# Edge-pass matmul operands padded to 128 partitions: weights, hidden features, edge features, type one-hots and relation tables, with their presets and loads

A Trainium2 kernel in raw Bass, reviewed for correctness before it was run.

## The reference

~~~python
import numpy as np
import jax
import jax.numpy as jnp
def _softmax(x, axis=-1):
    return jax.nn.softmax(x, axis=axis)
def _gelu(x):
    return jax.nn.gelu(x, approximate=True)
def _silu(x):
    return jax.nn.silu(x)
def _sigmoid(x):
    return jax.nn.sigmoid(x)
def _layernorm(x, axis=-1, eps=1e-05):
    m = jnp.mean(x, axis=axis, keepdims=True)
    v = jnp.var(x, axis=axis, keepdims=True)
    return (x - m) / jnp.sqrt(v + eps)
def _scatter_add(tgt, idx, src, axis=0):
    return tgt.at[idx].add(src)
def _segment_sum(src, seg, n):
    return jax.ops.segment_sum(src, seg, n)
kernel_name = 'mk_gnn_resnorm_d2_gnn_r8_b03b77'
def setup_inputs(seed: int=0):
    np.random.seed(seed)
    _w = jnp.asarray
    def _rec_inputs():
        import jax
        import jax.numpy as jnp
        _gk = jax.random.key(seed)
        x = 8.953e-05 + 1 * jax.random.normal(jax.random.fold_in(_gk, 1), (12500, 16), jnp.float32)
        src = jax.random.randint(jax.random.fold_in(_gk, 2), (400000,), 0, 12500, jnp.int32)
        dst = jnp.minimum((12500 * jax.random.uniform(jax.random.fold_in(_gk, 3), (400000,)) ** 2.0).astype(jnp.int32), 99999)
        _o = jnp.argsort(dst, stable=True)
        src = src[_o]
        dst = dst[_o]
        edge_attr_16 = -0.00010739 + 0.99994 * jax.random.normal(jax.random.fold_in(_gk, 12), (400000, 16), jnp.float32)
        edge_attr_3 = -1.09012e-05 + 0.99985 * jax.random.normal(jax.random.fold_in(_gk, 13), (400000, 3), jnp.float32)
        edge_attr_48 = -3.69585e-06 + 0.999911 * jax.random.normal(jax.random.fold_in(_gk, 14), (400000, 48), jnp.float32)
        edge_type_90 = jax.random.randint(jax.random.fold_in(_gk, 16), (400000,), 0, 90, jnp.int32)
        return (x, src, dst, edge_attr_16, edge_attr_3, edge_attr_48, edge_type_90)
    x, src, dst, edge_attr_16, edge_attr_3, edge_attr_48, edge_type_90 = _rec_inputs()
    def _L0_gnn_setup():
        import jax, jax.numpy as jnp
        import numpy as np
        NS, NV = (16, 4)
        EPS = 1e-05
        N_NODES, N_EDGES = (5000, 50000)
        def _bn_scalar(x, g, b):
            m = x.mean(0)
            v = ((x - m) ** 2).mean(0)
            return (x - m) / jnp.sqrt(v + EPS) * g + b
        def _seg_mean(x, idx, n):
            s = jax.ops.segment_sum(x, idx, num_segments=n)
            c = jax.ops.segment_sum(jnp.ones((idx.shape[0],), x.dtype), idx, num_segments=n)
            return s / jnp.maximum(c, 1.0)[:, None]
        def _edge_weights(edge_attr, w1, b1, w2, b2):
            h = jax.nn.relu(edge_attr @ w1 + b1)
            return h @ w2 + b2
        def _forward(node_attr, edge_attr, edge_vec, fc0_w1, fc0_b1, fc0_w2, fc0_b2, fc1_w1, fc1_b1, fc1_w2, fc1_b2, bn0_gs, bn0_bs, bn0_gv, bn1_gs, bn1_bs, edge_index):
            N = node_attr.shape[0]
            E = edge_attr.shape[0]
            src, dst = (edge_index[0], edge_index[1])
            rhat = edge_vec / (jnp.linalg.norm(edge_vec, axis=-1, keepdims=True) + 1e-12)
            sh1 = rhat * float(np.sqrt(3.0))
            w = _edge_weights(edge_attr, fc0_w1, fc0_b1, fc0_w2, fc0_b2)
            wa = w[:, :NS * NS].reshape(E, NS, NS)
            wb = w[:, NS * NS:].reshape(E, NS, NV)
            x = node_attr[dst]
            inv = float(1.0 / np.sqrt(NS))
            msg_s = jnp.einsum('ei,eij->ej', x, wa) * inv
            msg_v = jnp.einsum('ei,eij,ec->ejc', x, wb, sh1) * inv
            msg = jnp.concatenate([msg_s, msg_v.reshape(E, NV * 3)], axis=-1)
            out = _seg_mean(msg, src, N)
            s0 = _bn_scalar(out[:, :NS], bn0_gs, bn0_bs)
            v0 = out[:, NS:].reshape(N, NV, 3)
            vn = jnp.sqrt((v0 ** 2).mean(axis=(0, 2)) + EPS)
            v0 = v0 / vn[None, :, None] * bn0_gv[None, :, None]
            w = _edge_weights(edge_attr, fc1_w1, fc1_b1, fc1_w2, fc1_b2)
            wa = w[:, :NS * NS].reshape(E, NS, NS)
            wb = w[:, NS * NS:].reshape(E, NV, NS)
            s = s0[dst]
            v = v0[dst]
            path_a = jnp.einsum('ei,eij->ej', s, wa)
            path_b = jnp.einsum('eic,ec,eij->ej', v, sh1, wb) * float(1.0 / np.sqrt(3.0))
            msg = (path_a + path_b) * float(1.0 / np.sqrt(NS + NV))
            node1 = _seg_mean(msg, src, N)
            return _bn_scalar(node1, bn1_gs, bn1_bs)
        key = jax.random.key(seed)
        ks = jax.random.split(key, 8)
        d = 3 * NS
        wn = NS * NS + NS * NV
        g = lambda k, shape, sc: jax.random.normal(k, shape, jnp.float32) * sc
        return {'node_attr': g(ks[0], (N_NODES, NS), 1.0), 'edge_attr': g(ks[1], (N_EDGES, d), 1.0), 'edge_vec': g(ks[2], (N_EDGES, 3), 1.0), 'fc0_w1': g(ks[3], (d, d), d ** (-0.5)), 'fc0_b1': jnp.zeros((d,), jnp.float32), 'fc0_w2': g(ks[4], (d, wn), d ** (-0.5)), 'fc0_b2': jnp.zeros((wn,), jnp.float32), 'fc1_w1': g(ks[5], (d, d), d ** (-0.5)), 'fc1_b1': jnp.zeros((d,), jnp.float32), 'fc1_w2': g(ks[6], (d, wn), d ** (-0.5)), 'fc1_b2': jnp.zeros((wn,), jnp.float32), 'bn0_gs': jnp.ones((NS,), jnp.float32), 'bn0_bs': jnp.zeros((NS,), jnp.float32), 'bn0_gv': jnp.ones((NV,), jnp.float32), 'bn1_gs': jnp.ones((NS,), jnp.float32), 'bn1_bs': jnp.zeros((NS,), jnp.float32), 'edge_index': jax.random.randint(ks[7], (2, N_EDGES), 0, N_NODES)}
    _L0_gnn_all = _L0_gnn_setup()
    _L0_gnn_in = {k: v for k, v in _L0_gnn_all.items() if k in ('fc0_w1', 'fc0_b1', 'fc0_w2', 'fc0_b2', 'fc1_w1', 'fc1_b1', 'fc1_w2', 'fc1_b2', 'bn0_gs', 'bn0_bs', 'bn0_gv', 'bn1_gs', 'bn1_bs')}
    del _L0_gnn_all
    def _L1_gnn_setup():
        import jax, jax.numpy as jnp
        import numpy as np
        N, E, IN, OUT, R, B = (6250, 100000, 16, 16, 90, 30)
        key = jax.random.key(seed)
        ks = jax.random.split(key, 9)
        h = jax.random.normal(ks[0], (N, IN), dtype=jnp.float32)
        he = jax.random.normal(ks[1], (E, IN), dtype=jnp.float32)
        Ws = jax.random.normal(ks[2], (OUT, IN), dtype=jnp.float32) * 0.1
        Wa = jax.random.normal(ks[3], (1, 3 * OUT), dtype=jnp.float32) * 0.1
        weight = jax.random.normal(ks[4], (B, IN, OUT), dtype=jnp.float32) * 0.1
        w_comp = jax.random.normal(ks[5], (R, B), dtype=jnp.float32) * 0.1
        src = jax.random.randint(ks[6], (E,), 0, N)
        dst = jax.random.randint(ks[7], (E,), 0, N)
        rel_type = jax.random.randint(ks[8], (E,), 0, R)
        return {'h': h, 'he': he, 'Ws': Ws, 'Wa': Wa, 'weight': weight, 'w_comp': w_comp, 'src': src, 'dst': dst, 'rel_type': rel_type}
    _L1_gnn_all = _L1_gnn_setup()
    _L1_gnn_in = {k: v for k, v in _L1_gnn_all.items() if k in ('Ws', 'Wa', 'weight', 'w_comp')}
    del _L1_gnn_all
    return {'x': x, 'src': src, 'dst': dst, 'edge_attr_16': edge_attr_16, 'edge_attr_3': edge_attr_3, 'edge_attr_48': edge_attr_48, 'edge_type_90': edge_type_90, 'L0_gnn_fc0_w1': _L0_gnn_in['fc0_w1'], 'L0_gnn_fc0_b1': _L0_gnn_in['fc0_b1'], 'L0_gnn_fc0_w2': _L0_gnn_in['fc0_w2'], 'L0_gnn_fc0_b2': _L0_gnn_in['fc0_b2'], 'L0_gnn_fc1_w1': _L0_gnn_in['fc1_w1'], 'L0_gnn_fc1_b1': _L0_gnn_in['fc1_b1'], 'L0_gnn_fc1_w2': _L0_gnn_in['fc1_w2'], 'L0_gnn_fc1_b2': _L0_gnn_in['fc1_b2'], 'L0_gnn_bn0_gs': _L0_gnn_in['bn0_gs'], 'L0_gnn_bn0_bs': _L0_gnn_in['bn0_bs'], 'L0_gnn_bn0_gv': _L0_gnn_in['bn0_gv'], 'L0_gnn_bn1_gs': _L0_gnn_in['bn1_gs'], 'L0_gnn_bn1_bs': _L0_gnn_in['bn1_bs'], 'L1_gnn_Ws': _L1_gnn_in['Ws'], 'L1_gnn_Wa': _L1_gnn_in['Wa'], 'L1_gnn_weight': _L1_gnn_in['weight'], 'L1_gnn_w_comp': _L1_gnn_in['w_comp']}
def reference(x, src, dst, edge_attr_16, edge_attr_3, edge_attr_48, edge_type_90, L0_gnn_fc0_w1, L0_gnn_fc0_b1, L0_gnn_fc0_w2, L0_gnn_fc0_b2, L0_gnn_fc1_w1, L0_gnn_fc1_b1, L0_gnn_fc1_w2, L0_gnn_fc1_b2, L0_gnn_bn0_gs, L0_gnn_bn0_bs, L0_gnn_bn0_gv, L0_gnn_bn1_gs, L0_gnn_bn1_bs, L1_gnn_Ws, L1_gnn_Wa, L1_gnn_weight, L1_gnn_w_comp):
    import jax
    import jax.numpy as jnp
    def _L0_gnn_ref(node_attr, edge_attr, edge_vec, fc0_w1, fc0_b1, fc0_w2, fc0_b2, fc1_w1, fc1_b1, fc1_w2, fc1_b2, bn0_gs, bn0_bs, bn0_gv, bn1_gs, bn1_bs, edge_index):
        import jax, jax.numpy as jnp
        import numpy as np
        NS, NV = (16, 4)
        EPS = 1e-05
        N_NODES, N_EDGES = (5000, 50000)
        def _bn_scalar(x, g, b):
            m = x.mean(0)
            v = ((x - m) ** 2).mean(0)
            return (x - m) / jnp.sqrt(v + EPS) * g + b
        def _seg_mean(x, idx, n):
            s = jax.ops.segment_sum(x, idx, num_segments=n)
            c = jax.ops.segment_sum(jnp.ones((idx.shape[0],), x.dtype), idx, num_segments=n)
            return s / jnp.maximum(c, 1.0)[:, None]
        def _edge_weights(edge_attr, w1, b1, w2, b2):
            h = jax.nn.relu(edge_attr @ w1 + b1)
            return h @ w2 + b2
        def _forward(node_attr, edge_attr, edge_vec, fc0_w1, fc0_b1, fc0_w2, fc0_b2, fc1_w1, fc1_b1, fc1_w2, fc1_b2, bn0_gs, bn0_bs, bn0_gv, bn1_gs, bn1_bs, edge_index):
            N = node_attr.shape[0]
            E = edge_attr.shape[0]
            src, dst = (edge_index[0], edge_index[1])
            rhat = edge_vec / (jnp.linalg.norm(edge_vec, axis=-1, keepdims=True) + 1e-12)
            sh1 = rhat * float(np.sqrt(3.0))
            w = _edge_weights(edge_attr, fc0_w1, fc0_b1, fc0_w2, fc0_b2)
            wa = w[:, :NS * NS].reshape(E, NS, NS)
            wb = w[:, NS * NS:].reshape(E, NS, NV)
            x = node_attr[dst]
            inv = float(1.0 / np.sqrt(NS))
            msg_s = jnp.einsum('ei,eij->ej', x, wa) * inv
            msg_v = jnp.einsum('ei,eij,ec->ejc', x, wb, sh1) * inv
            msg = jnp.concatenate([msg_s, msg_v.reshape(E, NV * 3)], axis=-1)
            out = _seg_mean(msg, src, N)
            s0 = _bn_scalar(out[:, :NS], bn0_gs, bn0_bs)
            v0 = out[:, NS:].reshape(N, NV, 3)
            vn = jnp.sqrt((v0 ** 2).mean(axis=(0, 2)) + EPS)
            v0 = v0 / vn[None, :, None] * bn0_gv[None, :, None]
            w = _edge_weights(edge_attr, fc1_w1, fc1_b1, fc1_w2, fc1_b2)
            wa = w[:, :NS * NS].reshape(E, NS, NS)
            wb = w[:, NS * NS:].reshape(E, NV, NS)
            s = s0[dst]
            v = v0[dst]
            path_a = jnp.einsum('ei,eij->ej', s, wa)
            path_b = jnp.einsum('eic,ec,eij->ej', v, sh1, wb) * float(1.0 / np.sqrt(3.0))
            msg = (path_a + path_b) * float(1.0 / np.sqrt(NS + NV))
            node1 = _seg_mean(msg, src, N)
            return _bn_scalar(node1, bn1_gs, bn1_bs)
        return _forward(node_attr, edge_attr, edge_vec, fc0_w1, fc0_b1, fc0_w2, fc0_b2, fc1_w1, fc1_b1, fc1_w2, fc1_b2, bn0_gs, bn0_bs, bn0_gv, bn1_gs, bn1_bs, edge_index)
    def _L1_gnn_ref(h, he, Ws, Wa, weight, w_comp, src, dst, rel_type):
        import jax, jax.numpy as jnp
        import numpy as np
        N, E, IN, OUT, R, B = (6250, 100000, 16, 16, 90, 30)
        n_nodes, in_dim = h.shape
        num_bases, _, out_dim = weight.shape
        num_rels = w_comp.shape[0]
        V = weight.reshape(in_dim, num_bases, out_dim)
        W_rel = jnp.matmul(w_comp, V).reshape(num_rels, in_dim, out_dim)
        h_src = h[src]
        z_src = h_src @ Ws.T
        z_dst = h[dst] @ Ws.T
        z_e = he @ Ws.T
        e = jnp.concatenate([z_src, z_e, z_dst], axis=1) @ Wa.T
        msg = jnp.einsum('ei,eio->eo', h_src, W_rel[rel_type]) * e
        h_out = jax.ops.segment_sum(msg, dst, num_segments=n_nodes)
        return h_out
    edge_index = jnp.stack([src, dst])
    x = _layernorm(x + _L0_gnn_ref(x, edge_attr_48, edge_attr_3, L0_gnn_fc0_w1, L0_gnn_fc0_b1, L0_gnn_fc0_w2, L0_gnn_fc0_b2, L0_gnn_fc1_w1, L0_gnn_fc1_b1, L0_gnn_fc1_w2, L0_gnn_fc1_b2, L0_gnn_bn0_gs, L0_gnn_bn0_bs, L0_gnn_bn0_gv, L0_gnn_bn1_gs, L0_gnn_bn1_bs, edge_index), axis=-1)
    x = _layernorm(x + _L1_gnn_ref(x, edge_attr_16, L1_gnn_Ws, L1_gnn_Wa, L1_gnn_weight, L1_gnn_w_comp, src, dst, edge_type_90), axis=-1)
    return x
_drawn_inputs = setup_inputs
def setup_inputs(seed=0):
    import zlib
    import numpy as np
    out = dict(_drawn_inputs(seed))
    spreads = {'L0_gnn_fc0_b1': (0.0, 0.1),
     'L0_gnn_fc0_b2': (0.0, 0.1),
     'L0_gnn_fc1_b1': (0.0, 0.1),
     'L0_gnn_fc1_b2': (0.0, 0.1),
     'L0_gnn_bn0_gs': (1.0, 0.2),
     'L0_gnn_bn0_bs': (0.0, 0.1),
     'L0_gnn_bn0_gv': (1.0, 0.2),
     'L0_gnn_bn1_gs': (1.0, 0.2),
     'L0_gnn_bn1_bs': (0.0, 0.1)}
    factors = {}
    for name, (base, spread) in spreads.items():
        noise = np.random.default_rng([zlib.crc32(name.encode()), seed]).standard_normal(out[name].shape)
        drawn = base * np.exp(spread * noise) if base else spread * noise
        out[name] = jnp.asarray(drawn.astype(out[name].dtype))
    for name, factor in factors.items():
        out[name] = (out[name] * factor).astype(out[name].dtype)
    return out
~~~

## The kernel before

This version passed the check below.

Parts that the change does not touch are left out, as marked.

~~~python
from contextlib import ExitStack
import concourse.bass as bass
from concourse import mybir
FP32 = mybir.dt.float32
BF16 = mybir.dt.bfloat16
U16 = mybir.dt.uint16
I32 = mybir.dt.int32
ALU = mybir.AluOpType
ACT = mybir.ActivationFunctionType
AX = mybir.AxisListType
P = 128
N = 12500
E = 400000
NT = E // P
G = 5
U = 5
GE = G * P
NG = NT // G
TURNS = NG // U
NS, NV = 16, 4
DE = 3 * NS
DH = 2 * DE
J = NS + NV
W = NS * J
R, NB = 90, 30
BLK = (N + P - 1) // P
NPAD = BLK * P
LAST = N - (BLK - 1) * P
ROWS = NPAD + P
F0, F1 = 32, 16
EPS = 1e-5
BATCHES = [(0, 2), (2, 5)]
BANK = 512
BATCH = 14
ROWS_AT = G * F0
# ... lines 36 to 56 left out
def build(nc, x, eaT, he, ev, indices, dst_cols, dst_first, meta, w1, b1, w2, bn0, bn1, ws, wa, basis, comp, out):
    ctx = ExitStack()
    with ctx:
        def sb(name, shape, dt=FP32, on=ctx):
            return on.enter_context(nc.sbuf_tensor(name, shape, dt))
        def ps(name, shape, on=ctx):
            return on.enter_context(nc.psum_tensor(name, shape, FP32))
        def sem(name, on=ctx):
            return on.enter_context(nc.semaphore(name))
        def dram(name, shape, dt=FP32):
            return nc.dram_tensor(name, shape, dt, kind="Internal").ap()
# ... lines 68 to 73 left out
        sv_parts = dram("sv_parts", [ROWS, 3 * F0], BF16)
        short = dram("short", [3, E], U16)
        hidden1 = dram("hidden1", [DE, E])
        x1_tab = dram("x1_tab", [NPAD, NS])
        rel_flat = dram("rel_flat", [R * NS * NS])
        ones = sb("ones", [P, P])
        upper = sb("upper", [P, P])
        spare = sb("spare", [P, 1])
        spare_i = sb("spare_i", [P, 1], I32)
        lane = sb("lane", [P, 1])
        lane_i = sb("lane_i", [P, 1], I32)
        diff_i = sb("diff_i", [P, P], I32)
        places_i = sb("places_i", [P, P], I32)
        places = sb("places", [P, P])
        eye = sb("eye", [F0, F0])
        mask = sb("mask", [P, BLK])
        node_i = sb("node_i", [P, BLK], I32)
        w1_sb = sb("w1_sb", [DH, DH])
        b1_sb = sb("b1_sb", [DH, 1])
        w2_sb = sb("w2_sb", [DH + 1, 2, W])
        bn0_sb = sb("bn0_sb", [P, 2 * NS + NV])
        bn1_sb = sb("bn1_sb", [P, 2 * NS])
        ws_sb = sb("ws_sb", [NS, NS])
        wa_sb = sb("wa_sb", [NS, 3])
        wa_rep = sb("wa_rep", [NS, 3, P])
        u_all = sb("u_all", [P, 3, NS])
        rel_parts = sb("rel_parts", [R, 3, (NS + 1) * NS], BF16)
        rhat = sb("rhat", [P, NT, 3])
        x_sb = sb("x_sb", [P, BLK, NS])
        x1_sb = sb("x1_sb", [P, BLK, NS])
        inv_count = sb("inv_count", [P, BLK])
        first = sb("first", [P, NG], I32)
        minus_node = sb("minus_node", [P, NG])
        from_first = sb("from_first", [P, NT])
        dest_all = sb("dest_all", [P, NT], I32)
        outside = sb("outside", [P, 1], I32)
        def split_rows(chain, src, parts, rest):
            chain(nc.vector.tensor_copy(parts[:, :, 0, :], src))
            chain(nc.vector.tensor_tensor(rest[0], src, parts[:, :, 0, :], ALU.subtract))
            chain(nc.vector.tensor_copy(parts[:, :, 1, :], rest[0]))
            chain(nc.vector.tensor_tensor(rest[1], rest[0], parts[:, :, 1, :], ALU.subtract))
            chain(nc.vector.tensor_copy(parts[:, :, 2, :], rest[1]))
        with ExitStack() as st:
            zeros = sb("zeros", [P, 2 * ROWS * F0 // P // 2], on=st)
            basis_sb = sb("basis_sb", [NB, NS * NS], on=st)
            comp_sb = sb("comp_sb", [NB, R], on=st)
            rel_p = sb("rel_p", [R, NS * NS], on=st)
            rel_io = sb("rel_io", [R, NS, NS], on=st)
            rel_oi = sb("rel_oi", [R, NS + 1, NS], on=st)
            rest = sb("rest", [R, 2, (NS + 1) * NS], on=st)
            ev_sb = sb("ev_sb", [P, NT, 3], on=st)
            len2 = sb("len2", [P, NT], on=st)
# ... lines 126 to 128 left out
            long_sb = rhat[:].rearrange("p t k -> p (t k)").rearrange("p (k t) -> p k t", k=3).bitcast(I32)
            short_sb = sb("short_sb", [P, 3, NT], U16, on=st)
            x_split = dest_all[:, 0:BLK * 3 * NS // 2].bitcast(BF16).rearrange("p (b k f) -> p b k f", k=3, f=NS)
            x_rest = [x1_sb[:], root[:, 0:BLK * NS].rearrange("p (b f) -> p b f", f=NS)]
# ... lines 133 to 160 left out
            def _(sp):
# ... lines 162 to 166 left out
                sp.dma_start(ev_sb[:], ev).then_inc(ev_in, 16)
                load(w1_sb[:], w1)
                load(b1_sb[:], b1)
                load(w2_sb[:], w2)
                load(bn0_sb[:], bn0.partition_broadcast(P))
                load(bn1_sb[:], bn1.partition_broadcast(P))
                load(ws_sb[:], ws)
                load(wa_sb[:], wa)
# ... lines 175 to 178 left out
                load(x_sb[0:LAST, BLK - 1, :], x[(BLK - 1) * P:N, :])
                load(first[:], dst_first.partition_broadcast(P))
                load(dst_sb, dst_cols)
                sp.wait_ge(shortened, 1)
                for k in range(3):
                    sp.dma_start(short[k:k + 1, :].rearrange("a (p c) -> (a p) c", p=P), short_sb[:, k, :]).then_inc(short_out, 16)
                for a in acc0 + acc1 + acc2:
                    width = ROWS * a.shape[1] // P
                    sp.dma_start(a.rearrange("(p r) f -> p (r f)", p=P), zeros[:, 0:width]).then_inc(cleared, 16)
                sp.wait_ge(rel_copied, 1)
                sp.dma_start(rel_flat.rearrange("(i r o) -> r i o", i=NS, r=R),
# ... lines 190 to 193 left out
                sp.dma_start(x_tab[0:NPAD, :].rearrange("(b p) f -> p b f", p=P), x_sb[:]).then_inc(x_out, 16)
                sp.dma_start(x_tab[NPAD:ROWS, :], zeros[:, 0:NS]).then_inc(x_out, 16)
                sp.dma_start(sv_tab[NPAD:ROWS, :], zeros[:, 0:F0]).then_inc(x_out, 16)
                sp.wait_ge(cleared, 16 * 3 * G)
                sp.wait_ge(split, 1)
                sp.dma_start(x_parts[0:NPAD, :].rearrange("(b p) f -> p b f", p=P),
                             x_split.rearrange("p b k f -> p b (k f)")).then_inc(x_out, 16)
                no_parts = zeros[:, 0:3 * F0 // 2].bitcast(BF16)
                sp.dma_start(x_parts[NPAD:ROWS, :], no_parts[:, 0:3 * NS]).then_inc(x_out, 16)
                sp.dma_start(sv_parts[NPAD:ROWS, :], no_parts).then_inc(x_out, 16)
# ... lines 204 to 210 left out
                nc.gpsimd.iota(spare_i[:], pattern=[[0, 1]], base=NPAD, channel_multiplier=1)
                nc.gpsimd.iota(node_i[:], pattern=[[P, BLK]], base=0, channel_multiplier=1).then_inc(iotas, 1)
            @block.vector
            def _(dve):
                done = [0]
                def chain(ins):
                    ins.then_inc(step, 1)
                    done[0] += 1
                    dve.wait_ge(step, done[0])
                nc.vector.memset(zeros[:], 0.0).then_inc(zeroed, 1)
                nc.vector.memset(x_sb[:, BLK - 1, :], 0.0).then_inc(zeroed, 1)
                nc.vector.memset(ones[:], 1.0)
                dve.wait_ge(iotas, 1)
                nc.vector.tensor_scalar(upper[:], diff_i[:], 0.0, None, ALU.is_ge)
                nc.vector.tensor_copy(lane[:], lane_i[:])
                nc.vector.tensor_copy(places[:], places_i[:])
                nc.vector.tensor_scalar(eye[:], diff_i[0:F0, 0:F0], 0.0, None, ALU.is_equal)
                dve.wait_ge(long_in, 16 * 3)
                nc.vector.tensor_copy(short_sb[:], long_sb).then_inc(shortened, 1)
                nc.vector.tensor_copy(spare[:], spare_i[:])
                nc.vector.tensor_scalar(mask[:], node_i[:], float(N), None, ALU.is_lt)
                dve.wait_ge(loaded, 16 * n_loads[0])
                nc.vector.tensor_copy(wa_rep[:], wa_sb[:, :].unsqueeze(2).broadcast_to([NS, 3, P])).then_inc(wa_ready, 1)
                split_rows(chain, x_sb[:], x_split, x_rest)
                nc.vector.drain().then_inc(split, 1)
                by_group = lambda a: a.rearrange("p (n g) -> p n g", g=G)
                chain(nc.vector.tensor_tensor(by_group(from_first[:]), by_group(dst_sb),
                                              first[:, :].unsqueeze(2).broadcast_to([P, NG, G]), ALU.subtract))
                nc.vector.tensor_scalar(minus_node[:], first[:], lane[:], -1.0, ALU.add, ALU.mult)
                chain(nc.vector.tensor_scalar(away[:], from_first[:], 0.0, None, ALU.is_lt))
                chain(nc.vector.reduce_sum(n_out[:, 0:1], away[:], AX.X))
                chain(nc.vector.tensor_scalar(away[:], from_first[:], float(P - 1), None, ALU.is_gt))
                chain(nc.vector.reduce_sum(n_out[:, 1:2], away[:], AX.X))
                nc.vector.tensor_tensor(n_out[:, 2:3], n_out[:, 0:1], n_out[:, 1:2], ALU.add).then_inc(counted, 1)
# ... lines 245 to 252 left out
                dve.wait_ge(rooted, 1)
                chain(nc.vector.tensor_scalar(inv, root, 1e-30, None, ALU.add))
                chain(nc.vector.reciprocal(inv, inv))
                chain(nc.vector.tensor_tensor(inv, inv, len2[:], ALU.mult))
                chain(nc.vector.tensor_tensor(root, root, inv, ALU.add))
                chain(nc.vector.tensor_scalar(root, root, 0.5, 1e-12, ALU.mult, ALU.add))
                chain(nc.vector.reciprocal(inv, root))
                nc.vector.tensor_tensor(rhat[:], ev_sb[:], inv.unsqueeze(2).broadcast_to([P, NT, 3]), ALU.mult)
                dve.wait_ge(rel_in, 16)
                nc.vector.tensor_copy(rel_oi[:, 1:, :], rel_io[:].rearrange("r i o -> r o i"))
                chain(nc.vector.tensor_copy(rel_oi[:, 0, :], u_all[0:R, 0, :]))
                flat = rel_oi[:].rearrange("r o i -> r (o i)")
                chain(nc.vector.tensor_copy(rel_parts[:, 0, :], flat))
                chain(nc.vector.tensor_tensor(rest[:, 0, :], flat, rel_parts[:, 0, :], ALU.subtract))
                chain(nc.vector.tensor_copy(rel_parts[:, 1, :], rest[:, 0, :]))
                chain(nc.vector.tensor_tensor(rest[:, 1, :], rest[:, 0, :], rel_parts[:, 1, :], ALU.subtract))
                chain(nc.vector.tensor_copy(rel_parts[:, 2, :], rest[:, 1, :]))
            @block.scalar
            def _(act):
                act.wait_ge(squared, 1)
                nc.scalar.activation(root, len2[:], ACT.Sqrt).then_inc(rooted, 1)
            @block.tensor
            def _(pe):
                pe.wait_ge(wa_ready, 1)
                nc.tensor.matmul(ps_rel[:], comp_sb[:], basis_sb[:], start=True, stop=True)
                for k in range(3):
                    mm = nc.tensor.matmul(ps_u[:, k, :], wa_rep[:, k, :], ws_sb[:], start=True, stop=True)
                mm.then_inc(products, 1)
                pe.wait_ge(counted, 1)
                nc.tensor.matmul(ps_out[:], ones[:], n_out[:, 2:3], start=True, stop=True).then_inc(out_total, 1)
        def pass_semaphores(layer, st):
            named = lambda what, layers=(0, 1, 2): sem(f"{what}_{layer}", st) if layer in layers else None
            in_ready = [named(f"in_ready{u}") for u in range(U)]
            rows_ready = [named(f"rows_ready{u}") for u in range(U)]
            hidden_out = [named(f"hidden_out{u}", (0,)) for u in range(U)]
# ... lines 288 to 312 left out
            table_out = named("table_out", (2,))
            return (in_ready, rows_ready, hidden_out, added, preset, passed, hid_mm, hid_ready, w_done, mult_done,
                    same_ready, msg_ready, summed, sums_taken, dest_ready, last_ready, offset_ready, turned, filled,
                    reduced, att_ready, measured, reads_ready, rows_mm, rows_taken, placed, turned_up, block_taken, table_out)
        def edge_pass(layer, windowed, semaphores):
            (in_ready, rows_ready, hidden_out, added, preset, passed, hid_mm, hid_ready, w_done, mult_done,
             same_ready, msg_ready, summed, sums_taken, dest_ready, last_ready, offset_ready, turned, filled,
             reduced, att_ready, measured, reads_ready, rows_mm, rows_taken, placed, turned_up, block_taken, table_out) = semaphores
# ... lines 321 to 332 left out
            with ExitStack() as st:
# ... lines 334 to 344 left out
                else:
                    keys = sb(name("keys"), [P, U, GE], U16, on=st)
                    same = sb(name("same"), [P, U, G, P], on=st)
                    later = sb(name("later"), [P, U, G], on=st)
                    last = sb(name("last"), [P, U, G], on=st)
                    dest = sb(name("dest"), [P, U, G], I32, on=st)
                    sums = sb(name("sums"), [P, U, G, fw], on=st)
                if by_window:
                    targets = sb(name("targets"), [P, U, GE], U16, on=st)
                    distance = sb(name("distance"), [P, GE], on=st)
                    reads = sb(name("reads"), [P, U, GE], BF16, on=st)
                    window = sb(name("window"), [P, U, 3, gw], BF16, on=st)
                if conv:
                    hid = sb(name("hid"), [DH + 1, U, GE], on=st)
                    turn_prod = sb(name("turn_prod"), [P, U, G, 3 * NV], on=st)
                else:
                    types = sb(name("types"), [R, U, GE], U16, on=st)
                    onehot = sb(name("onehot"), [R, U, GE], BF16, on=st)
                    he_sb = sb(name("he_sb"), [P, U, G, NS], on=st)
                    he_prod = sb(name("he_prod"), [P, U, G, NS], on=st)
                    edge = sb(name("edge"), [P, U, G], on=st)
                    att = sb(name("att"), [P, U, G], on=st)
                if layer == 0:
                    feat = sb(name("feat"), [DH, U, GE], on=st)
                    ps_h = ps(name("ps_h"), [DH, 2, BANK], on=st)
                block = st.enter_context(nc.Block())
                dests = 2 if layer == 0 else 1
                loads = 3 + (layer == 2) + 2 * by_window - into_window
                @block.sync
                def _(sp):
                    def load(turn, u):
                        n = turn * U + u
                        if layer == 0:
                            need(sp, hid_mm, n - U + 1)
                        if layer == 1:
                            need(sp, w_done, 2 * (n - U + 1))
# ... lines 381 to 390 left out
                        sp.sem_inc(passed)
                        if not by_window:
                            need(sp, mult_done, 2 * (n - U + 1))
                            sp.sem_inc(passed)
                        e0 = n * GE
                        sp.dma_start(idx[:, u], meta[bass.ds(n, 1)].rearrange("a p k g -> (a p) k g")).then_inc(in_ready[u], 16)
                        if layer == 0:
                            sp.dma_start(feat[0:DE, u, :], eaT[:, bass.ds(e0, GE)]).then_inc(in_ready[u], 16)
                        elif layer == 1:
                            sp.dma_start(hid[0:DE, u, :], hidden1[:, bass.ds(e0, GE)]).then_inc(in_ready[u], 16)
                        else:
                            sp.dma_start(he_sb[:, u], he[bass.ds(n, 1)].rearrange("a p g f -> (a p) g f")).then_inc(in_ready[u], 16)
                            sp.dma_start(types[:, u, :], short[2:3, bass.ds(e0, GE)].partition_broadcast(R)).then_inc(in_ready[u], 16)
                        if by_window:
                            sp.dma_start(targets[:, u, :], short[1:2, bass.ds(e0, GE)].partition_broadcast(P)).then_inc(in_ready[u], 16)
                            base = sp.value_load(first[0:1, bass.ds(n, 1)], min_val=0, max_val=N - 1)
                            sp.dma_start(window[:, u].rearrange("p k f -> p (k f)"),
                                         (x_parts, sv_parts)[layer][bass.ds(base, P), :]).then_inc(in_ready[u], 16)
                        if not into_window:
                            sp.dma_start(keys[:, u, :], short[key:key + 1, bass.ds(e0, GE)].partition_broadcast(P)).then_inc(in_ready[u], 16)
                    def store_hidden(turn, u):
                        n = turn * U + u
                        need(sp, hid_ready, n + 1)
                        sp.sem_inc(passed)
                        sp.dma_start(hidden1[:, bass.ds(n * GE, GE)], hid[DE:DH, u, :]).then_inc(hidden_out[u], 16)
                    need(sp, preset, 1)
                    pipelined(sp, [(0, load)] + ([(2, store_hidden)] if layer == 0 else []))
# ... lines 418 to 425 left out
                def _(pool):
                    def gather(turn, u):
                        n = turn * U + u
                        need(pool, in_ready[u], 16 * loads * (turn + 1))
                        need(pool, mult_done, 2 * (n - U + 1))
                        pool.sem_inc(passed)
                        for g in range(G):
                            nc.gpsimd.indirect_dma_start(
                                out=rows[:, u, g, :], out_offset=None, in_=table,
                                in_offset=bass.IndirectOffsetOnAxis(ap=idx[:, u, frm, g:g + 1], axis=0),
                            ).then_inc(rows_ready[u], 16)
                    def add(turn, u):
# ... lines 438 to 440 left out
                        for g in range(G):
                            need(pool, added[g], 16 * n)
                            pool.sem_inc(passed)
                            nc.gpsimd.indirect_dma_start(
                                out=acc[g], out_offset=bass.IndirectOffsetOnAxis(ap=dest[:, u, g:g + 1], axis=0),
                                in_=sums[:, u, g, :], in_offset=None, compute_op=ALU.add,
                            ).then_inc(added[g], 16)
                    pipelined(pool, ([] if by_window else [(0, gather)]) + ([] if into_window else [(4, add)]))
# ... lines 449 to 452 left out
                def _(pe):
                    def hidden(turn, u):
                        n = turn * U + u
                        need(pe, in_ready[u], 16 * loads * (turn + 1))
                        need(pe, hid_ready, n)
                        pe.sem_inc(passed)
                        for c in range(2):
                            mm = nc.tensor.matmul(ps_h[:, c, 0:GE // 2], w1_sb[:],
                                                  feat[:, u, c * (GE // 2):(c + 1) * (GE // 2)], start=True, stop=True)
                        mm.then_inc(hid_mm, 1)
                    def read_window(turn, u):
                        n = turn * U + u
                        need(pe, in_ready[u], 16 * loads * (turn + 1))
                        need(pe, reads_ready, n + 1)
                        need(pe, rows_taken, n)
# ... lines 468 to 473 left out
                    def weights(turn, u, g):
                        n = turn * U + u
                        if g == 0:
                            if layer == 1:
                                need(pe, in_ready[u], 16 * loads * (turn + 1))
                            else:
                                need(pe, hid_ready, n + 1)
# ... lines 481 to 483 left out
                        if conv:
                            mm = nc.tensor.matmul(ps_w[:, g, 0:wcols], hid[:, u, g * P:(g + 1) * P], w2_sb[:, layer, :],
                                                  start=True, stop=True)
                        else:
# ... lines 488 to 527 left out
                def _(act):
                    def find_reads(turn, u):
                        n = turn * U + u
                        need(act, in_ready[u], 16 * loads * (turn + 1))
                        need(act, reads_ready, n)
                        nc.scalar.activation(distance[:], targets[:, u, :], ACT.Abs,
                                             bias=minus_node[:, bass.ds(n, 1)]).then_inc(measured, 1)
                        need(act, measured, n + 1)
                        need(act, rows_mm, n - U + 1)
                        nc.scalar.activation(reads[:, u, :], distance[:], ACT.Relu, bias=ones[:, 0:1],
                                             scale=-1.0).then_inc(reads_ready, 1)
                    def relu(turn, u):
# ... lines 540 to 542 left out
                        need(act, hidden_out[u], 16 * turn)
                        nc.scalar.activation(hid[0:DH, u, :].rearrange("p (c e) -> p c e", c=2), ps_h[:, :, 0:GE // 2],
                                             ACT.Relu, bias=b1_sb[:]).then_inc(hid_ready, 1)
                    def take_rows(turn, u):
# ... lines 547 to 552 left out
                    def take_sums(turn, u):
# ... lines 554 to 562 left out
                        if layer == 0:
                            nc.scalar.activation(dest_all[:, bass.ds(n * G, G)], later[:, u, :], ACT.Identity,
                                                 bias=spare[:]).then_inc(dest_ready, 1)
                        if layer == 1:
                            nc.scalar.activation(dest[:, u, :], dest_all[:, bass.ds(n * G, G)], ACT.Copy).then_inc(dest_ready, 1)
                    need(act, preset, 1)
                    steps = ([(0, find_reads)] if by_window else []) + ([(1, relu)] if layer == 0 else [])
                    steps += ([(1, take_rows)] if by_window else []) + ([] if into_window else [(4, take_sums)])
                    if steps:
                        pipelined(act, steps)
                @block.vector
                def _(dve):
                    if conv:
                        nc.vector.memset(hid[0:DH, :, :], 0.0)
                        nc.vector.memset(hid[DH:DH + 1, :, :], 1.0)
                    if layer == 0:
                        nc.vector.memset(feat[0:DH, :, :], 0.0)
                        nc.vector.memset(msg[:, :, :, J + 3 * NV:J + 3 * NV + 1], 1.0)
                        nc.vector.memset(msg[:, :, :, J + 3 * NV + 1:], 0.0)
                    if into_window:
                        nc.vector.memset(table_sb[:], 0.0)
                    nc.vector.drain().then_inc(preset, 1)
                    need(dve, preset, 1)
                    def find_same(turn, u):
                        n = turn * U + u
                        need(dve, in_ready[u], 16 * loads * (turn + 1))
                        need(dve, summed, n - U + 1)
                        if find_dests:
                            need(dve, dest_ready, (n - U + 1) * dests)
# ... lines 592 to 599 left out
                    def find_last(turn, u):
                        n = turn * U + u
                        need(dve, same_ready, n + 1)
                        nc.vector.tensor_scalar(last[:, u, :], later[:, u, :], 1.0, None, ALU.is_equal).then_inc(last_ready, 1)
                    def find_offset(turn, u):
                        n = turn * U + u
                        need(dve, last_ready, n + 1)
                        nc.vector.scalar_tensor_tensor(out=later[:, u, :], in0=idx[:, u, to, :], scalar=spare[:], in1=last[:, u, :],
                                                       op0=ALU.subtract, op1=ALU.mult).then_inc(offset_ready, 1)
                    def find_place(turn, u):
                        n = turn * U + u
                        need(dve, summed, n - U + 1)
                        for g in range(G):
                            ins = nc.vector.tensor_scalar(in_window[:, u, g, :], places[:], from_first[:, bass.ds(n * G + g, 1)],
                                                          None, ALU.is_equal)
                        ins.then_inc(same_ready, 1)
                    def place(turn, u):
                        n = turn * U + u
                        base = dve.value_load(first[0:1, bass.ds(n, 1)], min_val=0, max_val=N - 1)
                        part = table_sb[:, bass.ds(base, P)]
                        need(dve, placed, n)
                        need(dve, summed, n + 1)
                        nc.vector.tensor_tensor(part, ps_sum[0:fw, 0:P], part, ALU.add).then_inc(placed, 1)
                    def find_type(turn, u):
                        n = turn * U + u
                        need(dve, in_ready[u], 16 * loads * (turn + 1))
                        need(dve, w_done, 2 * (n - U + 1))
                        nc.vector.tensor_scalar(onehot[:, u, :], types[:, u, :], lane[0:R, :], None,
                                                ALU.is_equal).then_inc(hid_ready, 1)
                    def edge_products(turn, u):
                        nc.vector.tensor_tensor(he_prod[:, u], he_sb[:, u],
                                                u_all[:, 1:2, :].broadcast_to([P, G, NS]), ALU.mult).then_inc(turned, 1)
                    def edge_sums(turn, u):
                        need(dve, turned, turn * U + u + 1)
                        nc.vector.reduce_sum(edge[:, u, :], he_prod[:, u], AX.X).then_inc(filled, 1)
                    def rows_here(turn, u):
                        n = turn * U + u
                        if by_window:
                            need(dve, rows_taken, n + 1)
                        else:
                            need(dve, rows_ready[u], 16 * G * (turn + 1))
                    def directions(n):
                        return rhat[:, bass.ds(n * G, G), :].unsqueeze(2).broadcast_to([P, G, NV, 3])
                    def along_products(turn, u):
                        n = turn * U + u
# ... lines 645 to 708 left out
        def node_stage(layer):
            fw = (F0, F1, F0)[layer]
            acc = (acc0, acc1, acc2)[layer]
            with ExitStack() as st:
# ... lines 713 to 739 left out
                def _(sp):
                    for g in range(G):
                        sp.dma_start(parts[:, g], acc[g][0:NPAD, :].rearrange("(b p) f -> p b f", p=P)).then_inc(in_ready, 16)
                    sp.wait_ge(finished, 1)
                    if layer == 0:
# ... lines 745 to 767 left out
                def _(dve):
# ... lines 769 to 776 left out
                    def inverse_root(a, root, out_, spare_, k):
# ... lines 778 to 783 left out
                        chain(nc.vector.reciprocal(out_, spare_))
                    def rows_of(a, n=None):
                        return a.unsqueeze(1).broadcast_to([P, BLK, a.shape[-1]])
                    def layernorm(dst, src):
                        chain(nc.vector.reduce_sum(per[:, 0, :], src, AX.X))
                        chain(nc.vector.tensor_scalar(per[:, 0, :], per[:, 0, :], 1.0 / NS, None, ALU.mult))
                        chain(nc.vector.tensor_tensor(src, src, per[:, 0, :].unsqueeze(2).broadcast_to([P, BLK, NS]), ALU.subtract))
                        chain(nc.vector.tensor_tensor(sq[:, :, 0:NS], src, src, ALU.mult))
                        chain(nc.vector.reduce_sum(per[:, 1, :], sq[:, :, 0:NS], AX.X))
                        chain(nc.vector.tensor_scalar(per[:, 1, :], per[:, 1, :], 1.0 / NS, EPS, ALU.mult, ALU.add))
                        inverse_root(per[:, 1, :], per[:, 2, :], per[:, 3, :], per[:, 4, :], roots - 1)
                        chain(nc.vector.tensor_tensor(dst, src, per[:, 3, :].unsqueeze(2).broadcast_to([P, BLK, NS]), ALU.mult))
                    dve.wait_ge(in_ready, 16 * G)
                    chain(nc.vector.tensor_tensor(tot[:], parts[:, 0], parts[:, 1], ALU.add))
                    for g in range(2, G):
                        chain(nc.vector.tensor_tensor(tot[:], tot[:], parts[:, g], ALU.add))
                    if layer < 2:
                        if layer == 0:
                            chain(nc.vector.tensor_scalar(inv_count[:], tot[:, :, NS + 3 * NV], 1.0, None, ALU.max))
                            chain(nc.vector.reciprocal(inv_count[:], inv_count[:]))
                        scale = 0.25 if layer == 0 else float((NS + NV) ** -0.5)
                        chain(nc.vector.tensor_scalar(per[:, 5, :], inv_count[:], scale, None, ALU.mult))
                        chain(nc.vector.tensor_tensor(y[:, :, 0:NS], tot[:, :, 0:NS],
                                                      per[:, 5, :].unsqueeze(2).broadcast_to([P, BLK, NS]), ALU.mult))
                        chain(nc.vector.memset(row[:], 0.0))
                        chain(nc.vector.reduce_sum(row[:, 0, 0:NS], y[:, :, 0:NS].rearrange("p b f -> p f b"), AX.X))
                        over_nodes(None, 0)
                        chain(nc.vector.tensor_scalar(row[:, 3, 0:NS], ps_t[:, 0, 0:NS], 1.0 / N, None, ALU.mult))
                        chain(nc.vector.tensor_tensor(y[:, :, 0:NS], y[:, :, 0:NS], rows_of(row[:, 3, 0:NS]), ALU.subtract))
                        chain(nc.vector.tensor_tensor(y[:, :, 0:NS], y[:, :, 0:NS],
                                                      mask[:, :].unsqueeze(2).broadcast_to([P, BLK, NS]), ALU.mult))
                        chain(nc.vector.tensor_tensor(sq[:, :, 0:NS], y[:, :, 0:NS], y[:, :, 0:NS], ALU.mult))
                        chain(nc.vector.reduce_sum(row[:, 0, 0:NS], sq[:, :, 0:NS].rearrange("p b f -> p f b"), AX.X))
                        if layer == 0:
                            chain(nc.vector.tensor_scalar(per[:, 5, :], inv_count[:], 0.25 * 3.0 ** 0.5, None, ALU.mult))
                            chain(nc.vector.tensor_tensor(y[:, :, J:F0], tot[:, :, NS:NS + 3 * NV],
                                                          per[:, 5, :].unsqueeze(2).broadcast_to([P, BLK, 3 * NV]), ALU.mult))
                            chain(nc.vector.tensor_tensor(sq[:, :, J:F0], y[:, :, J:F0], y[:, :, J:F0], ALU.mult))
                            chain(nc.vector.reduce_sum(row[:, 1, 0:3 * NV], sq[:, :, J:F0].rearrange("p b f -> p f b"), AX.X))
                            chain(nc.vector.reduce_sum(row[:, 0, NS:J], row[:, 1, 0:3 * NV].rearrange("p (k c) -> p k c", c=3), AX.X))
                        over_nodes(None, 1)
                        chain(nc.vector.tensor_scalar(row[:, 1, 0:NS], ps_t[:, 1, 0:NS], 1.0 / N, EPS, ALU.mult, ALU.add))
                        if layer == 0:
# ... lines 827 to 859 left out
            node_stage(layer)
def kernel(x, src, dst, edge_attr_16, edge_attr_3, edge_attr_48, edge_type_90, L0_gnn_fc0_w1, L0_gnn_fc0_b1, L0_gnn_fc0_w2,
           L0_gnn_fc0_b2, L0_gnn_fc1_w1, L0_gnn_fc1_b1, L0_gnn_fc1_w2, L0_gnn_fc1_b2, L0_gnn_bn0_gs, L0_gnn_bn0_bs,
           L0_gnn_bn0_gv, L0_gnn_bn1_gs, L0_gnn_bn1_bs, L1_gnn_Ws, L1_gnn_Wa, L1_gnn_weight, L1_gnn_w_comp):
    import numpy as np
    import concourse.bacc as bacc
    from concourse.bass_utils import run_bass_kernel_spmd as run
    def tiles(a):
        return a.reshape(NT, P, *a.shape[1:]).swapaxes(0, 1)
    def groups(a):
        return a.reshape(NG, G, P).transpose(0, 2, 1)
    def second(w, b, by_output):
        w = np.concatenate([w, np.zeros((DH - DE, W), np.float32), b[None]], 0)
        wa, wb = w[:, :NS * NS].reshape(-1, NS, NS), w[:, NS * NS:]
        if by_output:
            wb = wb.reshape(-1, NS, NV)
            return np.concatenate([wb, wa], 2).transpose(0, 2, 1).reshape(-1, W)
        wb = wb.reshape(-1, NV, NS)
        return np.concatenate([wa, wb], 1).transpose(0, 2, 1).reshape(-1, W)
    (x, src, dst, edge_attr_16, edge_attr_3, edge_attr_48, edge_type_90) = (
        np.asarray(a) for a in (x, src, dst, edge_attr_16, edge_attr_3, edge_attr_48, edge_type_90))
    f = np.asarray
    ins = {
        "x": x,
        "eaT": edge_attr_48.T,
        "he": edge_attr_16.reshape(NG, G, P, NS).transpose(0, 2, 1, 3),
        "ev": tiles(edge_attr_3),
        "indices": np.stack([src, dst, edge_type_90]),
        "dst_cols": tiles(dst),
        "dst_first": dst[None, ::GE],
        "meta": np.stack([groups(dst), groups(src)], 2),
        "w1": np.concatenate([np.concatenate([f(L0_gnn_fc0_w1), f(L0_gnn_fc1_w1)], 1), np.zeros((DH - DE, DH), np.float32)], 0),
        "b1": np.concatenate([f(L0_gnn_fc0_b1), f(L0_gnn_fc1_b1)])[:, None],
        "w2": np.stack([second(f(L0_gnn_fc0_w2), f(L0_gnn_fc0_b2), True), second(f(L0_gnn_fc1_w2), f(L0_gnn_fc1_b2), False)], 1),
        "bn0": np.concatenate([f(L0_gnn_bn0_gs), f(L0_gnn_bn0_bs), f(L0_gnn_bn0_gv)])[None],
        "bn1": np.concatenate([f(L0_gnn_bn1_gs), f(L0_gnn_bn1_bs)])[None],
        "ws": f(L1_gnn_Ws),
        "wa": f(L1_gnn_Wa).reshape(3, NS).T,
        "basis": f(L1_gnn_weight).reshape(NS, NB, NS).transpose(1, 0, 2).reshape(NB, NS * NS),
        "comp": f(L1_gnn_w_comp).T,
    }
    ins = {k: np.ascontiguousarray(v) for k, v in ins.items()}
    nc = bacc.Bacc("TRN2", target_bir_lowering=False, num_devices=1)
    args = {k: nc.dram_tensor(k, v.shape, mybir.dt.from_np(v.dtype), kind="ExternalInput").ap() for k, v in ins.items()}
    out = nc.dram_tensor("out", (N, NS), FP32, kind="ExternalOutput").ap()
# ... lines 905 to 907 left out
~~~

## The change

The change gives every matmul operand of the three edge passes a full 128-partition contraction instead of 96, 97 or 90 rows. The host pads `w1` and `w2` with zero rows. On chip, `hid`, `feat` and `rel_parts` are cleared over all partitions, with the bias row of `hid` set to one. The relation types are broadcast to all 128 partitions, so the one-hot rows past 90 come out as zero. The added terms are all zero times zero, so the results stay the same while the matmuls use the whole height of the array.

~~~diff
--- before.py
+++ after.py
@@ -87,18 +87,18 @@
         places = sb("places", [P, P])
         eye = sb("eye", [F0, F0])
         mask = sb("mask", [P, BLK])
         node_i = sb("node_i", [P, BLK], I32)
-        w1_sb = sb("w1_sb", [DH, DH])
+        w1_sb = sb("w1_sb", [P, DH])
         b1_sb = sb("b1_sb", [DH, 1])
-        w2_sb = sb("w2_sb", [DH + 1, 2, W])
+        w2_sb = sb("w2_sb", [P, 2, W])
         bn0_sb = sb("bn0_sb", [P, 2 * NS + NV])
         bn1_sb = sb("bn1_sb", [P, 2 * NS])
         ws_sb = sb("ws_sb", [NS, NS])
         wa_sb = sb("wa_sb", [NS, 3])
         wa_rep = sb("wa_rep", [NS, 3, P])
         u_all = sb("u_all", [P, 3, NS])
-        rel_parts = sb("rel_parts", [R, 3, (NS + 1) * NS], BF16)
+        rel_parts = sb("rel_parts", [P, 3, (NS + 1) * NS], BF16)
         rhat = sb("rhat", [P, NT, 3])
         x_sb = sb("x_sb", [P, BLK, NS])
         x1_sb = sb("x1_sb", [P, BLK, NS])
         inv_count = sb("inv_count", [P, BLK])
@@ -219,8 +219,9 @@
                     dve.wait_ge(step, done[0])
                 nc.vector.memset(zeros[:], 0.0).then_inc(zeroed, 1)
                 nc.vector.memset(x_sb[:, BLK - 1, :], 0.0).then_inc(zeroed, 1)
                 nc.vector.memset(ones[:], 1.0)
+                nc.vector.memset(rel_parts[:], 0.0)
                 dve.wait_ge(iotas, 1)
                 nc.vector.tensor_scalar(upper[:], diff_i[:], 0.0, None, ALU.is_ge)
                 nc.vector.tensor_copy(lane[:], lane_i[:])
                 nc.vector.tensor_copy(places[:], places_i[:])
@@ -261,13 +262,13 @@
                 dve.wait_ge(rel_in, 16)
                 nc.vector.tensor_copy(rel_oi[:, 1:, :], rel_io[:].rearrange("r i o -> r o i"))
                 chain(nc.vector.tensor_copy(rel_oi[:, 0, :], u_all[0:R, 0, :]))
                 flat = rel_oi[:].rearrange("r o i -> r (o i)")
-                chain(nc.vector.tensor_copy(rel_parts[:, 0, :], flat))
-                chain(nc.vector.tensor_tensor(rest[:, 0, :], flat, rel_parts[:, 0, :], ALU.subtract))
-                chain(nc.vector.tensor_copy(rel_parts[:, 1, :], rest[:, 0, :]))
-                chain(nc.vector.tensor_tensor(rest[:, 1, :], rest[:, 0, :], rel_parts[:, 1, :], ALU.subtract))
-                chain(nc.vector.tensor_copy(rel_parts[:, 2, :], rest[:, 1, :]))
+                chain(nc.vector.tensor_copy(rel_parts[0:R, 0, :], flat))
+                chain(nc.vector.tensor_tensor(rest[:, 0, :], flat, rel_parts[0:R, 0, :], ALU.subtract))
+                chain(nc.vector.tensor_copy(rel_parts[0:R, 1, :], rest[:, 0, :]))
+                chain(nc.vector.tensor_tensor(rest[:, 1, :], rest[:, 0, :], rel_parts[0:R, 1, :], ALU.subtract))
+                chain(nc.vector.tensor_copy(rel_parts[0:R, 2, :], rest[:, 1, :]))
             @block.scalar
             def _(act):
                 act.wait_ge(squared, 1)
                 nc.scalar.activation(root, len2[:], ACT.Sqrt).then_inc(rooted, 1)
@@ -354,19 +355,19 @@
                     distance = sb(name("distance"), [P, GE], on=st)
                     reads = sb(name("reads"), [P, U, GE], BF16, on=st)
                     window = sb(name("window"), [P, U, 3, gw], BF16, on=st)
                 if conv:
-                    hid = sb(name("hid"), [DH + 1, U, GE], on=st)
+                    hid = sb(name("hid"), [P, U, GE], on=st)
                     turn_prod = sb(name("turn_prod"), [P, U, G, 3 * NV], on=st)
                 else:
-                    types = sb(name("types"), [R, U, GE], U16, on=st)
-                    onehot = sb(name("onehot"), [R, U, GE], BF16, on=st)
+                    types = sb(name("types"), [P, U, GE], U16, on=st)
+                    onehot = sb(name("onehot"), [P, U, GE], BF16, on=st)
                     he_sb = sb(name("he_sb"), [P, U, G, NS], on=st)
                     he_prod = sb(name("he_prod"), [P, U, G, NS], on=st)
                     edge = sb(name("edge"), [P, U, G], on=st)
                     att = sb(name("att"), [P, U, G], on=st)
                 if layer == 0:
-                    feat = sb(name("feat"), [DH, U, GE], on=st)
+                    feat = sb(name("feat"), [P, U, GE], on=st)
                     ps_h = ps(name("ps_h"), [DH, 2, BANK], on=st)
                 block = st.enter_context(nc.Block())
                 dests = 2 if layer == 0 else 1
                 loads = 3 + (layer == 2) + 2 * by_window - into_window
@@ -399,9 +400,9 @@
                         elif layer == 1:
                             sp.dma_start(hid[0:DE, u, :], hidden1[:, bass.ds(e0, GE)]).then_inc(in_ready[u], 16)
                         else:
                             sp.dma_start(he_sb[:, u], he[bass.ds(n, 1)].rearrange("a p g f -> (a p) g f")).then_inc(in_ready[u], 16)
-                            sp.dma_start(types[:, u, :], short[2:3, bass.ds(e0, GE)].partition_broadcast(R)).then_inc(in_ready[u], 16)
+                            sp.dma_start(types[:, u, :], short[2:3, bass.ds(e0, GE)].partition_broadcast(P)).then_inc(in_ready[u], 16)
                         if by_window:
                             sp.dma_start(targets[:, u, :], short[1:2, bass.ds(e0, GE)].partition_broadcast(P)).then_inc(in_ready[u], 16)
                             base = sp.value_load(first[0:1, bass.ds(n, 1)], min_val=0, max_val=N - 1)
                             sp.dma_start(window[:, u].rearrange("p k f -> p (k f)"),
@@ -572,12 +573,12 @@
                         pipelined(act, steps)
                 @block.vector
                 def _(dve):
                     if conv:
-                        nc.vector.memset(hid[0:DH, :, :], 0.0)
+                        nc.vector.memset(hid[:], 0.0)
                         nc.vector.memset(hid[DH:DH + 1, :, :], 1.0)
                     if layer == 0:
-                        nc.vector.memset(feat[0:DH, :, :], 0.0)
+                        nc.vector.memset(feat[:], 0.0)
                         nc.vector.memset(msg[:, :, :, J + 3 * NV:J + 3 * NV + 1], 1.0)
                         nc.vector.memset(msg[:, :, :, J + 3 * NV + 1:], 0.0)
                     if into_window:
                         nc.vector.memset(table_sb[:], 0.0)
@@ -623,9 +624,9 @@
                     def find_type(turn, u):
                         n = turn * U + u
                         need(dve, in_ready[u], 16 * loads * (turn + 1))
                         need(dve, w_done, 2 * (n - U + 1))
-                        nc.vector.tensor_scalar(onehot[:, u, :], types[:, u, :], lane[0:R, :], None,
+                        nc.vector.tensor_scalar(onehot[:, u, :], types[:, u, :], lane[:], None,
                                                 ALU.is_equal).then_inc(hid_ready, 1)
                     def edge_products(turn, u):
                         nc.vector.tensor_tensor(he_prod[:, u], he_sb[:, u],
                                                 u_all[:, 1:2, :].broadcast_to([P, G, NS]), ALU.mult).then_inc(turned, 1)
@@ -868,9 +869,9 @@
         return a.reshape(NT, P, *a.shape[1:]).swapaxes(0, 1)
     def groups(a):
         return a.reshape(NG, G, P).transpose(0, 2, 1)
     def second(w, b, by_output):
-        w = np.concatenate([w, np.zeros((DH - DE, W), np.float32), b[None]], 0)
+        w = np.concatenate([w, np.zeros((DH - DE, W), np.float32), b[None], np.zeros((P - DH - 1, W), np.float32)], 0)
         wa, wb = w[:, :NS * NS].reshape(-1, NS, NS), w[:, NS * NS:]
         if by_output:
             wb = wb.reshape(-1, NS, NV)
             return np.concatenate([wb, wa], 2).transpose(0, 2, 1).reshape(-1, W)
@@ -887,9 +888,9 @@
         "indices": np.stack([src, dst, edge_type_90]),
         "dst_cols": tiles(dst),
         "dst_first": dst[None, ::GE],
         "meta": np.stack([groups(dst), groups(src)], 2),
-        "w1": np.concatenate([np.concatenate([f(L0_gnn_fc0_w1), f(L0_gnn_fc1_w1)], 1), np.zeros((DH - DE, DH), np.float32)], 0),
+        "w1": np.concatenate([np.concatenate([f(L0_gnn_fc0_w1), f(L0_gnn_fc1_w1)], 1), np.zeros((P - DE, DH), np.float32)], 0),
         "b1": np.concatenate([f(L0_gnn_fc0_b1), f(L0_gnn_fc1_b1)])[:, None],
         "w2": np.stack([second(f(L0_gnn_fc0_w2), f(L0_gnn_fc0_b2), True), second(f(L0_gnn_fc1_w2), f(L0_gnn_fc1_b2), False)], 1),
         "bn0": np.concatenate([f(L0_gnn_bn0_gs), f(L0_gnn_bn0_bs), f(L0_gnn_bn0_gv)])[None],
         "bn1": np.concatenate([f(L0_gnn_bn1_gs), f(L0_gnn_bn1_bs)])[None],
~~~

## The check

The check is the build for the chip, then a run in the instruction-level simulator with its race detector on. The run must end, and the outputs must be finite and agree with the reference within bounds. The ways it can end:

A. it passes
B. a data race: two accesses to the same memory (SBUF, PSUM or DRAM) that nothing orders, a PSUM bank conflict among them
C. a semaphore race: a wait that different increments can meet, or an increment or clear that is not ordered with a wait and can change what the wait sees
D. deadlock or hang: instructions wait on each other for ever, whether the build finds the cycle, the simulator stops, or the run times out
E. NaN or inf turns up in an output or on the way
F. wrong values: finite, but they differ from the reference by more than the check allows
G. a read of memory that was never written or still holds another tile's data, or an access out of bounds
H. the build refuses the kernel: no space, an operand or instruction that the hardware rules do not allow, or a check of the builder such as low-precision accumulation
I. the chip stops the program with an error

## The review, before the run

**Shapes.** With DE = 48 and DH = 96, `w1` becomes 48 + 80 = 128 rows by 96. `second` gives 48 + 48 + 1 + 31 = 128 rows, and the stack is [128, 2, 320]. Both match `w1_sb` and `w2_sb`. The bias stays in row 96, facing the ones row of `hid`. Safe.

**Unwritten reads.**
- `feat[:]` and `hid[:]` are cleared over all 128 partitions before `preset`.
- `rel_parts[:]` is cleared before rows 0 to 89 are filled.
- `types` is loaded with `partition_broadcast(P)`, and `onehot[:, u, :]` is written on all partitions.
- Types run from 0 to 89, so lanes 90 to 127 give zero and meet zero rows of `rel_parts`. No NaN enters a product.

**Space.** A tensor with fewer partitions already reserves its bytes on all 128. `hid` and `feat` stay at 5·640·4 = 12,800 bytes per partition. Nothing grows.

**Semaphores.** The `types` load is still one DMA with one increment of 16, so `loads` is unchanged. `find_type` still raises `hid_ready` once per group. No count moves.

**`rel_parts` on VectorE.** The new memset raises nothing itself, but several `chain` calls lie between it and `chain(nc.vector.tensor_copy(rel_parts[0:R, 0, :], flat))`. Each waits for a later VectorE instruction to complete. The old code already relied on this for `lane` and for the uncounted copy into `rel_oi[:, 1:, :]`. Safe.

**Cross-engine use of `hid` and `feat`.** The memsets end in `nc.vector.drain().then_inc(preset, 1)`. SP and ACT both wait with `need(..., preset, 1)` before their first DMA or `relu`. Rows 97 to 127 are never written again. Safe.

**The `hid` preset is the weak place.** The old pair was `memset(hid[0:DH, :, :], 0.0)` and `memset(hid[DH:DH + 1, :, :], 1.0)`. Those covered partitions 0–95 and 96, which are disjoint, so they needed no order. The new first memset covers `hid[:]`, partitions 0–127. The next instruction writes partition 96 again, all 5·640 fp32 of it.

Both run on VectorE, and no increment or wait stands between them. The drain and `need(dve, preset, 1)` come only after the second, so they order later users but not the pair. This happens in layers 0 and 1, wherever `conv` holds.

Program order probably leaves ones in row 96, so the values would likely be right. The check, however, has a race detector, and the surrounding code treats same-engine order as something a semaphore must supply:
- `chain` follows even `memset(row[:], 0.0)` before `reduce_sum(row[:, 0, 0:NS], ...)`, the same write-after-write shape.
- `find_reads` has `need(act, reads_ready, n)` before it overwrites `distance`, whose only reader is an earlier ACT instruction.
- `place` waits on its own `placed`.

No unwaited same-engine overlap is visible in the version that passed. The Trainium skill's page "VectorE: DVE Perf Modes" says the drain after each op does not make a same-engine read-after-write safe. It does not speak of write-after-write, so the open question is whether the detector exempts two in-order writes of one engine.

The `feat` and `msg` memsets overlap nothing. A `drain` with an increment and a wait between the two `hid` memsets would close the hole. Setting 0–95 to zero, then 96–127 to zero and waiting before row 96 would also do.

**Numerics.** Only exact zeros are added. Safe.

Chances: A 31%, B 61%, C 1%, D 1%, E 1%, F 1%, G 2%, H 2%, I 0%.

Forecast: B

## The result

The version failed with a data race.

~~~text
RaceCondition: Single-core race (core 0)
WRITE(hid_0w) without proper synchronization with prior op WRITE(hid_0w) which is DVE instruction #44, but this WRITE is only synchronized with DVE instructions through #43.
Prior Instruction I-2283 : DVE Memset out=[dt.float32@hid_0w_set:[[3200, 128], [1, 3200]]] mode=Const constant=0 
Current Instruction I-2284 : DVE Memset out=[dt.float32@hid_0w_set+307200:[[3200, 1], [1, 3200]]] mode=Const constant=1065353216 
~~~

## The repair

A later version passed the same check. Against the failing version:

~~~diff
--- before.py
+++ after.py
@@ -568,20 +568,20 @@
                             nc.scalar.activation(dest[:, u, :], dest_all[:, bass.ds(n * G, G)], ACT.Copy).then_inc(dest_ready, 1)
                     need(act, preset, 1)
                     steps = ([(0, find_reads)] if by_window else []) + ([(1, relu)] if layer == 0 else [])
                     steps += ([(1, take_rows)] if by_window else []) + ([] if into_window else [(4, take_sums)])
                     if steps:
                         pipelined(act, steps)
                 @block.vector
                 def _(dve):
                     if conv:
-                        nc.vector.memset(hid[:], 0.0)
-                        nc.vector.memset(hid[DH:DH + 1, :, :], 1.0)
+                        nc.vector.memset(hid[0:DH, :, :], 0.0)
+                        nc.vector.memset(hid[DH:P, :, :], 1.0)
                     if layer == 0:
                         nc.vector.memset(feat[:], 0.0)
                         nc.vector.memset(msg[:, :, :, J + 3 * NV:J + 3 * NV + 1], 1.0)
                         nc.vector.memset(msg[:, :, :, J + 3 * NV + 1:], 0.0)
                     if into_window:
                         nc.vector.memset(table_sb[:], 0.0)
                     nc.vector.drain().then_inc(preset, 1)
                     need(dve, preset, 1)
                     def find_same(turn, u):
~~~

## Why

The fault is the preset of `hid` at the top of the vector block in the edge pass. The passing version wrote `nc.vector.memset(hid[0:DH, :, :], 0.0)` and then `nc.vector.memset(hid[DH:DH + 1, :, :], 1.0)`. These covered partitions 0 to 95 and partition 96, so they shared no byte and needed no order.

The change widened only the first, to `nc.vector.memset(hid[:], 0.0)`. It now covers partitions 0 to 127, and the ones row lies inside it.

The tool message gives exactly this pair. One row of `hid` holds U · GE = 5 · 640 = 3200 elements. The prior write has the pattern `[[3200, 128], [1, 3200]]` with `constant=0`, which is all 128 rows. The current write starts at `+307200`, and 307200 / 3200 = 96 = DH, with one row of 3200 elements. Its constant 1065353216 is 0x3F800000, the bits of fp32 1.0.

Neither memset carries an increment, and no wait stands between them. The first increment after them is on `nc.vector.drain().then_inc(preset, 1)`, and the vector wait `need(dve, preset, 1)` follows that. These order later users after both memsets, but not the second memset after the first. The message says so: the prior write is DVE instruction #44, and the current one is synchronised only through #43. Being next to each other on one in-order queue is not accepted as an order.

The repair is `nc.vector.memset(hid[0:DH, :, :], 0.0)` with `nc.vector.memset(hid[DH:P, :, :], 1.0)`. The ranges are 0 to 95 and 96 to 127. They are disjoint again and still initialise every row. That cures the fault, because no byte has two unordered writers any more, and it costs no semaphore.

Rows 97 to 127 of `hid` now hold ones instead of zeros, so correctness moves to the weights. `second` appends `np.zeros((P - DH - 1, W), np.float32)` after the bias row, and its later slicing and transposing leave the row axis alone. Each of those 31 rows therefore adds 1 · 0. After the presets, the writers shown touch only rows below 96: `relu` writes `hid[0:DH, u, :]` and the layer 1 load writes `hid[0:DE, u, :]`.

Both changed lines belong to the cure. The rest of the padding stays in the repaired version and passed: `rel_parts`, `types`, `onehot`, `feat`, `w1` and `w2`. None of it caused the failure.

The run stopped at `hid_0w`, by its name the layer 0 tensor. Layer 1 takes the same `if conv:` branch, and the repair changes it for both, but the failing run reports nothing about it. What supplied the order through #43 lies outside the printed message. Keeping the full zero memset and adding an increment and wait before the ones row, on a semaphore other than `preset`, is a second possible cure, not run.

## On a chip

Probably only the checker objects. The Trainium skill's page "VectorE: DVE Perf Modes" gives a model in which a Vector instruction whose output starts in a different quadrant from the last output to the same memory is held until every earlier Vector instruction has finished; the zero memset starts at partition 0 and the ones memset at partition 96, so the ones should land last. That page marks it as a model that no vendor document describes, and no chip run is shown.

## The review in hindsight

The forecast was right and named the exact pair. The deciding step was to compare partition ranges before and after: "Those covered partitions 0–95 and 96, which are disjoint, so they needed no order", against the new first memset over 0 to 127. It then checked that the drain and `need(dve, preset, 1)` come only after the second memset.

The doubt it kept, whether the detector exempts two in-order writes of one engine, was fair. The surrounding code pointed the right way: `chain` and the waits in `find_reads` and `place` pay for same-engine order. The run settles it: this write-after-write is not exempt.

Two small gaps remain. The remedies it offered all kept zeros in rows 97 to 127. It had already counted 31 zero rows in `w2`, which shows that those rows of `hid` may hold any finite value, so ones over 96 to 127 needs no wait.

It also stopped at the page's read-after-write warning and said that the page does not speak of write-after-write. It did not use the quadrant rule on the same page, which bears on the chip, though not on the checker.

Its judgement that the `rel_parts` memset is ordered by the `chain` calls before the copies agrees with the repaired version, which keeps those lines and passed.

## What to carry to other kernels

When a padding change widens a fill, recompute the partition range of every neighbouring fill of the same tensor: two writes that were disjoint may now overlap, and this race detector did not accept VectorE's program order alone as ordering them. Prefer disjoint ranges to fill-then-patch. For a padded contraction, check that at least one operand's extra rows are zero and that the other's are initialised and finite; they need not both be zero, which leaves some freedom to choose ranges that do not overlap.
